# A change to a kernel

A Trainium2 kernel in raw Bass. Each change is traced through the code before it is run; then its result is given, and at the end why.

## The inputs

From the reference program:

~~~python
kernel_name = 'mk_flamingo_gated_d2_seqx_r4_3fc0b2'
~~~

The reference program's inputs, by name, type and shape:

~~~text
x: float32 [8, 112, 256]
ctx_1024: float32 [8, 375, 256]
mask_BxS_ik0: int32 [8, 112]
mask_BxS_ff1: float32 [8, 112]
mask_BxS2_ik0: int32 [8, 375]
g_xattn: float32 [2]
g_ffn: float32 [2]
L0_xattn_wq: float32 [256, 256]
L0_xattn_wk: float32 [256, 256]
L0_xattn_wv: float32 [256, 256]
L0_xattn_wo: float32 [256, 256]
L0_xattn_bq: float32 [256]
L0_xattn_bk: float32 [256]
L0_xattn_bv: float32 [256]
L0_xattn_bo: float32 [256]
L0_ffn_W: float32 [8, 256, 256]
L0_ffn_b: float32 [8, 256]
L0_ffn_Wg: float32 [8, 256]
L0_ffn_bg: float32 [8]
L1_xattn_Ws: float32 [256, 256]
L1_xattn_W: float32 [256, 256]
L1_xattn_w: float32 [256, 1]
L1_xattn_b: float32 [1, 256]
L1_xattn_Wcw: float32 [1, 256]
L1_xattn_bcw: float32 [1]
L1_xattn_Wcb: float32 [1, 256]
L1_xattn_bcb: float32 [1]
L1_ffn_mosa_router_w: float32 [256, 8]
L1_ffn_mosa_wqkv: float32 [256, 8, 192]
L1_ffn_mosa_wo: float32 [512, 256]
L1_ffn_dense_wqkv: float32 [256, 8, 192]
L1_ffn_dense_wo: float32 [512, 256]
~~~

## The kernel

This version passes the check below. Parts that the changes do not touch are left out, as marked.

~~~python
import concourse.bass as bass
from concourse import mybir
from contextlib import ExitStack
F32 = mybir.dt.float32
I32 = mybir.dt.int32
U32 = mybir.dt.uint32
ALU = mybir.AluOpType
ACT = mybir.ActivationFunctionType
AX_X = mybir.AxisListType.X
B, T, D = 8, 112, 256
TC = 375
DC = D // 128
PAIRS = B // 2
KT = 125
NKT = TC // KT
H0, DH0, PAD0 = 16, 16, 32
NE = 8
NH, HP = 8, 64
ROT = 32
KSEL = T // 8
CH = 16
NCH = -(-TC // CH)
TCP = NCH * CH
FRONT = TCP - TC
TCS = TCP + CH
NPAIRS = B * NCH // 2
NSTEPS = 2 * NPAIRS
SEG = 8
POOL_ROWS = 5
RING = 4
LOWEST = -3.4028234663852886e38
MASKED = -1e30
CONST = {}
# ... lines 34 to 38 left out
NCONST = _at
class Attention:
# ... lines 41 to 57 left out
    def tile(self, g):
        return self.score_sb[0:T, g % RING, 0:self.nh * self.keys]
    def heads(self, g):
        return self.tile(g).rearrange("p (h k) -> p h k", h=self.nh)
    def tensor(self, pe, i, scores, values, after):
        n = self.nh * self.nkt
        def do_scores(g):
            pe.wait_ge(self.scores_taken[g % 2], i * (self.tiles // 2) + g // 2)
            scores(g, self.score_ps[g % 2]).then_inc(self.scores_full, 1)
        def do_transposes(g):
            pe.wait_ge(self.probs_ready, i * self.tiles + g + 1)
            pe.wait_ge(self.probsT_taken[g % 2], i * (self.tiles // 2) + g // 2)
            for j in range(n):
                last = pe.transpose(self.probsT_ps[g % 2][0:self.kt, j * T:(j + 1) * T],
                                    self.tile(g)[:, j * self.kt:(j + 1) * self.kt], self.ident[0:T, 0:T])
            last.then_inc(self.probsT_full[g % RING], 1)
# ... lines 74 to 82 left out
    def vector(self, dve, i, mask, after):
        def first(g):
            dve.wait_ge(self.scores_full, i * self.tiles + g + 1)
            dve.wait_ge(self.probsT_full[g % RING], i * (self.tiles // RING) + g // RING)
            ps = self.score_ps[g % 2][0:T, 0:self.nh * self.keys].rearrange("p (h k) -> p h k", h=self.nh)
            dve.tensor_tensor(self.heads(g), ps, mask(g), ALU.add).then_inc(self.scores_taken[g % 2], 1)
            dve.wait_ge(self.scores_taken[g % 2], i * (self.tiles // 2) + g // 2 + 1)
            dve.tensor_reduce(self.max_sb[0:T, g % RING, 0:self.nh], self.heads(g), AX_X, ALU.max)\
               .then_inc(self.max_ready, 1)
        def second(g):
            dve.wait_ge(self.exp_ready, i * self.tiles + g + 1)
            dve.tensor_reduce(self.sum_sb[0:T, g % RING, 0:self.nh], self.heads(g), AX_X, ALU.add)\
               .then_inc(self.sum_ready, 1)
            dve.wait_ge(self.sum_ready, i * self.tiles + g + 1)
            dve.reciprocal(self.recip_sb[0:T, g % RING, 0:self.nh], self.sum_sb[0:T, g % RING, 0:self.nh])\
               .then_inc(self.recip_ready, 1)
# ... lines 99 to 106 left out
        def shift(g):
            before(g)
            pool.wait_ge(self.max_ready, i * self.tiles + g + 1)
            m = self.max_sb[0:T, g % RING, 0:self.nh].unsqueeze(2).to_broadcast([T, self.nh, self.keys])
            pool.tensor_tensor(self.heads(g), self.heads(g), m, ALU.subtract).then_inc(self.shifted, 1)
        def divide(g):
            pool.wait_ge(self.recip_ready, i * self.tiles + g + 1)
            r = self.recip_sb[0:T, g % RING, 0:self.nh].unsqueeze(2).to_broadcast([T, self.nh, self.keys])
            pool.tensor_tensor(self.heads(g), self.heads(g), r, ALU.mult).then_inc(self.probs_ready, 1)
# ... lines 116 to 122 left out
    def scalar(self, act, i, after):
        def exp(g):
            act.wait_ge(self.shifted, i * self.tiles + g + 1)
            act.activation(self.tile(g), self.tile(g), ACT.Exp, scale=self.scale).then_inc(self.exp_ready, 1)
        def take(g):
            act.wait_ge(self.probsT_full[g % RING], i * (self.tiles // RING) + g // RING + 1)
            act.wait_ge(self.values_done[g % 2], i * (self.tiles // 2) + g // 2)
            cols = self.nh * self.nkt * T
            act.activation(self.probsT_sb[g % 2][0:self.kt, 0:cols], self.probsT_ps[g % 2][0:self.kt, 0:cols],
                           ACT.Copy).then_inc(self.probsT_taken[g % 2], 1)
        for g in range(RING):
            exp(g)
# ... lines 135 to 139 left out
class Chain:
    def __init__(self, eng, sem, i, per, scratch=None):
        self.eng, self.sem, self.base, self.per, self.n, self.scratch = eng, sem, i * per, per, 0, scratch
    def __call__(self, ins, carry=False):
        self.n += 1
        ins.then_inc(self.sem, 1)
        self.eng.wait_ge(self.sem, self.base + self.n)
        if carry:
            self.eng.memset(self.scratch, 0.0)
    def end(self):
        assert self.n == self.per, (self.n, self.per)
def flamingo_kernel(nc, a, out):
    ctx = ExitStack()
    with ctx:
        scope = [ctx]
        def sb(name, shape, dt=F32):
            return scope[-1].enter_context(nc.sbuf_tensor(name, shape, dt))
        def stage_buffers():
            scope.append(ExitStack())
        def end_stage_buffers():
            scope.pop().close()
        sems = {}
        def sem(name):
            if name not in sems:
                sems[name] = ctx.enter_context(nc.semaphore(name))
            return sems[name]
        X = sb("X", [T, B, D])
        XN = [sb(f"XN{u}", [T, D]) for u in range(2)]
# ... lines 168 to 170 left out
        XT = [sb(f"XT{u}", [128, DC, T]) for u in range(2)]
        CT = [sb(f"CT{u}", [128, DC, TC]) for u in range(2)]
# ... lines 173 to 175 left out
        scratch = sb("scratch", [T, 1])
        var_eps = sb("var_eps", [T, 2, 2])
        ps = [ctx.enter_context(nc.psum_tensor(f"bank{n}", [128, 512], F32)) for n in range(8)]
        def const(name, rows=128):
            lo, hi = CONST[name]
            return consts[0:rows, lo:hi]
# ... lines 182 to 202 left out
        G = [sb(f"G{u}", [T, NE]) for u in range(2)]
        GT = [sb(f"GT{u}", [NE, T]) for u in range(2)]
        Y = sb("Y", [T, D])
# ... lines 206 to 214 left out
        XNA = sb("XNA", [T, B, D])
        live = sb("live", [1, 4, B, NCH])
        span = sb("span", [1, 8, B])
        steps_of = sb("steps_of", [1, 2, NSTEPS], I32)
        pairs_of = sb("pairs_of", [1, 2], I32)
        wqkv1 = sb("wqkv1", [128, DC, 3 * NH * HP])
        wo1 = sb("wo1", [128, 4, D])
# ... lines 222 to 233 left out
        KBD = [sb(f"KBD{u}", [128, H0 * KT]) for u in range(2)]
        V0 = [sb(f"V0{u}", [128, NKT, H0, PAD0]) for u in range(2)]
        MB = [sb(f"MB{u}", [T, TC]) for u in range(2)]
        O0 = sb("O0", [128, 4 * T])
        QBD = [sb(f"QBD{s}", [128, T]) for s in range(2)]
        end_stage_buffers()
        stage_buffers()
        FT = sb("FT", [128, DC, B * T])
        TT = sb("TT", [128, DC, B * TCS])
        H = [sb(f"H{v}", [128, DC, CH, T]) for v in range(2)]
        R = [sb(f"R{v}", [128, 4 * T]) for v in range(2)]
        RHO = sb("RHO", [T, B * TCS])
        weighed = [sb(f"weighed{u}", [T, 2, TC]) for u in range(2)]
        W = [sb(f"W{u}", [T, D]) for u in range(2)]
        soft = sb("soft", [T, 7, B])
        E = [sb(f"E{u}", [T, TC]) for u in range(2)]
# ... lines 250 to 253 left out
        RA = sb("RA", [T, 2, NH, ROT])
        RB = sb("RB", [T, 2, NH, ROT])
# ... lines 256 to 259 left out
        SC = sb("SC", [NH, B, T])
# ... lines 261 to 263 left out
        IDX = sb("IDX", [NH, B, KSEL])
        VAL = sb("VAL", [NH, B, KSEL])
        BD = sb("BD", [NH, NH, T])
        POSC = sb("POSC", [T, NH])
        GATE = sb("GATE", [T, NH])
        POSB = sb("POSB", [T, NH, T])
        OH = sb("OH", [T, NH, B, KSEL])
        OHB = sb("OHB", [T, B, NH, KSEL])
        MM = sb("MM", [T, NH, T])
        XG = sb("XG", [128, DC, NH, B, KSEL])
        CS = sb("CS", [T, NH, 2 * ROT])
        POSN = sb("POSN", [T, B])
        Z = sb("Z", [T, NH, D])
        Z2 = sb("Z2", [T, B, D])
        OHR = [sb(f"OHR{u}", [T, T]) for u in range(2)]
# ... lines 279 to 304 left out
        def link(dve, ins):
            steps["n"] += 1
            ins.then_inc(dve_step, 1)
            dve.wait_ge(dve_step, steps["n"])
        def layer_norm(dve, pair, n, taken):
            for u in range(2):
                dve.bn_stats(bn[:, u, :], X[:, bass.ds(2 * pair + u, 1), :]).then_inc(ln_step, 1)
            dve.wait_ge(ln_step, n * 4 + 2)
            dve.memset(scratch[:, :], 0.0)
# ... lines 314 to 322 left out
        def layer_norm_root(pool, n):
            pool.wait_ge(stats_ready, n + 1)
            pool.tensor_tensor(rstd[:, :], var_eps[:, 0, :], var_eps[:, 1, :], ALU.pow).then_inc(rstd_ready, 1)
        def transpose_xn(pe, b, n, u, bank, full):
            pe.wait_ge(xn_ready, n + 1)
            for c in range(DC):
                last = pe.transpose(bank[:, c * T:(c + 1) * T], XN[u][:, c * 128:(c + 1) * 128], ident[0:T, 0:T])
            last.then_inc(full, 1)
        def cross0(nkt):
# ... lines 332 to 338 left out
            AT, BT = 1 + kturns, 1 + nkt
# ... lines 340 to 346 left out
            def sync(sp):
                for u in range(2):
                    sp.dma_start(CT[u][:, :, :], a["ctxT"][:, :, u * TC:(u + 1) * TC]).then_inc(ctx0_in[u], 16)
                with sp.Fori(1, PAIRS) as i:
                    for u in range(2):
                        sp.wait_ge(b_full, (i - 1) * (2 * BT) + (u + 1) * BT)
                        sp.dma_start(CT[u][:, :, :], a["ctxT"][:, :, bass.ds((2 * i + u) * TC, TC)])\
                          .then_inc(ctx0_in[u], 16)
            def tensor(pe):
                with pe.Fori(0, PAIRS) as i:
                    for u in range(2):
                        b = 2 * i + u
                        at, bt = i * (2 * AT) + u * AT, i * (2 * BT) + u * BT
                        pe.wait_ge(a_taken, at)
                        transpose_xn(pe, b, b, u, ps[0], a_full)
                        pe.wait_ge(a_taken, at + 1)
                        pe.wait_ge(b_taken, bt)
                        for e in range(DC):
# ... lines 365 to 369 left out
                        for k in range(kturns):
                            pe.wait_ge(a_taken, at + 1 + k)
                            es = range(DC) if nkt == 1 else [k]
                            for j, e in enumerate(es):
# ... lines 374 to 413 left out
                    def after(g):
                        u, j = g // per, g % per
                        if j == per - 1:
                            b = 2 * i + u
                            pe.wait_ge(o_taken, b + 1)
                            pe.wait_ge(y_taken, b)
                            for q in range(4):
                                pe.matmul(ps[3][0:T, 0:D], O0[:, q * T:(q + 1) * T], wo0[:, q, :],
                                          start=(q == 0), stop=False)
                            pe.matmul(ps[3][0:T, 0:D], const("ones")[0:1, 0:T], bo0[:, :], start=False, stop=True)\
                              .then_inc(y_full, 1)
                    att.tensor(pe, i, scores, values, after)
            def scalar(act):
                with act.Fori(0, PAIRS) as i:
                    for u in range(2):
                        at = i * (2 * AT) + u * AT
                        act.wait_ge(a_full, at + 1)
                        act.activation(XT[u][:, :, :].rearrange("p c t -> p (c t)"), ps[0][:, 0:DC * T], ACT.Copy)\
                           .then_inc(a_taken, 1)
                        for k in range(kturns):
                            act.wait_ge(a_full, at + 2 + k)
                            es = range(DC) if nkt == 1 else [k]
                            for j, e in enumerate(es):
# ... lines 437 to 439 left out
                    def after(g):
                        if g % per == per - 1:
                            b = 2 * i + g // per
                            act.wait_ge(att.values_done[g % 2], i * (tiles // 2) + g // 2 + 1)
                            act.wait_ge(y_full, b)
                            act.activation(O0[:, :], ps[2][:, 0:4 * T], ACT.Copy).then_inc(o_taken, 1)
                    att.scalar(act, i, after)
            def vector(dve):
                with dve.Fori(0, PAIRS) as i:
# ... lines 449 to 465 left out
                    def mask(g):
                        if g % per == 0:
                            dve.wait_ge(mask_ready, 2 * i + g // per + 1)
                        return MB[g // per][:, 0:keys].unsqueeze(1).to_broadcast([T, nh, keys])
                    def after(g):
                        if g % per == per - 1:
                            b = 2 * i + g // per
                            dve.wait_ge(y_full, b + 1)
                            xb = X[:, bass.ds(b, 1), :].rearrange("p o d -> p (o d)")
                            dve.scalar_tensor_tensor(xb, ps[3][0:T, 0:D], tanh_gates[:, 0:1], xb,
                                                     ALU.mult, ALU.add).then_inc(y_taken, 1)
                        if g == per - 1:
                            layer_norm(dve, (i + 1) & (PAIRS - 1), i + 1,
                                       lambda: dve.wait_ge(a_full, i * (2 * AT) + AT + 1))
                    att.vector(dve, i, mask, after)
            def gpsimd(pool):
# ... lines 482 to 492 left out
                    def before(g):
                        if nkt == 1:
                            return
                        u, head = g // per, g % per
                        if head == 0:
                            pool.wait_ge(b_taken, i * (2 * BT) + u * BT + 1)
                        pool.wait_ge(att.scores_taken[g % 2], i * (tiles // 2) + g // 2)
                        pool.tensor_tensor(QBD[g % 2][:, :], QT0[u][:, head // 8, :],
                                           const("headmask")[:, head % 8:head % 8 + 1].to_broadcast([128, T]), ALU.mult)\
                            .then_inc(qbd_ready, 1)
                    def after(g):
                        if g == per - 1:
                            layer_norm_root(pool, i + 1)
# ... lines 506 to 544 left out
        def experts_scalar(act):
            with act.Fori(0, PAIRS) as i:
# ... lines 547 to 554 left out
                for u in range(2):
                    b = 2 * i + u
                    act.wait_ge(m_gt_full, b + 1)
                    act.activation(GT[u][:, :], ps[6][0:NE, 0:T], ACT.Copy).then_inc(m_gt_taken, 1)
        def experts_vector(dve):
            dve.wait_ge(consts_in, 16)
            with dve.Fori(0, PAIRS) as i:
                chain = Chain(dve, m_step, i, 2 * 7 + 2 * 5, scratch[:, :])
                for u in range(2):
# ... lines 564 to 566 left out
                    dve.wait_ge(m_logit_taken, b + 1)
                    dve.tensor_reduce(router[:, 0, 0:1], logit[:, :], AX_X, ALU.max, negate=True).then_inc(m_neg_max, 1)
                    dve.wait_ge(m_exp, b + 1)
                    chain(dve.reciprocal(router[:, 0, 2:3], router[:, 0, 1:2]))
# ... lines 571 to 578 left out
                    dve.wait_ge(m_gates, b + 1)
                layer_norm(dve, (i + 1) & (PAIRS - 1), PAIRS + i + 1, lambda: dve.wait_ge(m_a_full, 2 * i + 2))
                for u in range(2):
                    b = 2 * i + u
# ... lines 583 to 602 left out
        def experts_gpsimd(pool):
            with pool.Fori(0, PAIRS) as i:
                layer_norm_root(pool, PAIRS + i + 1)
# ... lines 606 to 613 left out
        c_added_v, c_added_p = sem("c_added_v"), sem("c_added_p")
        c_tanh = sem("c_tanh")
        c_dotted = sem("c_dotted")
        c_r_taken = sem("c_r_taken")
        c_rT_full = sem("c_rT_full")
        c_rho = sem("c_rho")
# ... lines 620 to 625 left out
        steps_set = sem("steps_set")
        def prepare_steps(dve):
# ... lines 628 to 634 left out
            for part in range(B // DC):
                link(dve, dve.tensor_copy(padded[:, :, FRONT:TCP], qmask_i[0:1, DC * part:DC * (part + 1), :]))
                link(dve, dve.tensor_reduce(live[:, 0, DC * part:DC * (part + 1), :],
                                            padded.rearrange("p b (c k) -> p b c k", k=CH), AX_X, ALU.max,
                                            apply_absolute_value=True))
            link(dve, dve.tensor_scalar(live[:, 1, :, :], live[:, 0, :, :], 0.0, None, ALU.is_gt))
            link(dve, dve.tensor_scalar(live[:, 2, 0, :], key, -1.0, float(NCH), ALU.mult, ALU.add))
# ... lines 642 to 650 left out
                                             ALU.mult, ALU.add))
            link(dve, dve.tensor_tensor(span[:, 4, :], span[:, 5, :], span[:, 3, :], ALU.subtract))
            link(dve, dve.tensor_tensor(span[:, 0, :], span[:, 2, :], span[:, 4, :], ALU.subtract))
            link(dve, dve.tensor_scalar(span[:, 0, :], span[:, 0, :], float(CH), None, ALU.mult))
            link(dve, dve.tensor_scalar(span[:, 1, :], index[:, 0:B], float(TCS), None, ALU.mult))
            link(dve, dve.tensor_tensor(span[:, 6, :], span[:, 0, :], span[:, 1, :], ALU.add))
            link(dve, dve.tensor_copy(span[:, 7, 0:1], span[:, 6, 0:1]))
            link(dve, dve.tensor_tensor(span[:, 7, 1:B], span[:, 6, 1:B], span[:, 6, 0:B - 1], ALU.subtract))
            started = free[:, 0:B * NSTEPS].rearrange("p (b s) -> p b s", b=B)
            link(dve, dve.tensor_tensor(started, index[:, 0:NSTEPS].unsqueeze(1).to_broadcast([1, B, NSTEPS]),
                                        span[:, 4, :].unsqueeze(2).to_broadcast([1, B, NSTEPS]), ALU.is_ge))
            total = free[:, B * NSTEPS:(B + 1) * NSTEPS]
            link(dve, dve.tensor_reduce(total, started.rearrange("p b s -> p s b"), AX_X, ALU.add))
            link(dve, dve.tensor_scalar(steps_of[:, 1, :], total, float(T), -float(T), ALU.mult, ALU.add))
            link(dve, dve.tensor_tensor(started, started, span[:, 7, :].unsqueeze(2).to_broadcast([1, B, NSTEPS]),
                                        ALU.mult))
            link(dve, dve.tensor_reduce(total, started.rearrange("p b s -> p s b"), AX_X, ALU.add))
            link(dve, dve.scalar_tensor_tensor(steps_of[:, 0, :], index[:, 0:NSTEPS], float(CH), total,
                                               ALU.mult, ALU.add))
            link(dve, dve.tensor_scalar(total[:, 0:NPAIRS], index[:, 0:NPAIRS], 2.0, span[:, 5, B - 1:B],
                                        ALU.mult, ALU.is_lt))
            link(dve, dve.tensor_reduce(span[:, 0, 0:1], total[:, 0:NPAIRS], AX_X, ALU.add))
            link(dve, dve.tensor_copy(pairs_of[:, 0:1], span[:, 0, 0:1]))
            dve.tensor_scalar(pairs_of[:, 1:2], span[:, 0, 0:1], -1.0, 0.0, ALU.add, ALU.max).then_inc(steps_set, 1)
            dve.wait_ge(steps_set, 1)
            dve.wait_ge(weights_c_in, 16 * 6)
            for e in range(DC):
# ... lines 678 to 682 left out
            ins.then_inc(reps_ready, 1)
        def steps_loop(eng, pair, last=None):
            pairs = eng.value_load(pairs_of[0:1, 0:1], min_val=0, max_val=NPAIRS)
            with eng.If(pairs > 0):
                pair(0, True)
            with eng.Fori(0, NPAIRS // SEG) as g:
                with eng.If(pairs > g * SEG + 1):
                    with eng.Fori(0, SEG) as k:
                        with eng.If(pairs > g * SEG + k + 1):
                            pair((g * SEG + k + 1).with_bounds(min_val=1, max_val=NPAIRS - 1), False)
            if last is not None:
                final = eng.value_load(pairs_of[0:1, 1:2], min_val=0, max_val=NPAIRS - 1)
                with eng.If(pairs > 0):
                    last(final + 1)
        def step_at(eng, table, j, v):
            return eng.value_load(steps_of[0:1, table, bass.ds(2 * j + v, 1)],
                                  min_val=0, max_val=(B * TCS - CH, (B - 1) * T)[table])
        def additive_sync(sp):
            sp.wait_ge(x_updated, B)
            for u in range(2):
                sp.dma_start(CT[u][:, :, :], a["ctxT"][:, :, u * TC:(u + 1) * TC]).then_inc(ctx1_in[u], 16)
            with sp.Fori(1, PAIRS) as i:
                for u in range(2):
                    sp.wait_ge(c_t_full, 4 * (i - 1) + 2 * u + 2)
                    sp.dma_start(CT[u][:, :, :], a["ctxT"][:, :, bass.ds((2 * i + u) * TC, TC)]).then_inc(ctx1_in[u], 16)
            for u in range(2):
                sp.wait_ge(c_t_full, 4 * (PAIRS - 1) + 2 * u + 2)
                sp.dma_start(CT[u][:, :, :], a["ctxT"][:, :, u * TC:(u + 1) * TC]).then_inc(ctx1_in[u], 16)
            with sp.Fori(1, PAIRS) as i:
                for u in range(2):
                    sp.wait_ge(c_ctx_used, 2 * (i - 1) + u + 1)
                    sp.dma_start(CT[u][:, :, :], a["ctxT"][:, :, bass.ds((2 * i + u) * TC, TC)]).then_inc(ctx1_in[u], 16)
        def additive_tensor(pe):
            pe.wait_ge(weights_c_in, 16 * 6)
# ... lines 717 to 737 left out
            pe.wait_ge(reps_ready, 1)
            pe.wait_ge(steps_set, 1)
            def back(j, v):
                pe.wait_ge(c_r_taken, 2 * j + v - 1)
                for k in range(4):
                    last = pe.transpose(ps[6 + v][0:T, k * 128:(k + 1) * 128], R[v][:, k * T:(k + 1) * T], ident)
                last.then_inc(c_rT_full, 1)
            def pair(j, first):
                for v in range(2):
                    if not first:
                        back(j, v)
                    for e in range(DC):
                        pe.wait_ge(c_tanh, 4 * j + 2 * v + e + 1)
                        for q in range(4):
                            last = pe.matmul(ps[4 + v][32 * q:32 * q + 32, 0:4 * T], w1_rep[:, e, :],
                                             H[v][:, e, 4 * q:4 * q + 4, :].rearrange("p k t -> p (k t)"),
                                             start=(e == 0), stop=(e == DC - 1))
                        last.then_inc(c_dotted, 1)
            steps_loop(pe, pair, lambda pairs: (back(pairs, 0), back(pairs, 1)))
            pe.wait_ge(c_f_taken, B)
# ... lines 758 to 768 left out
        def additive_scalar(act):
            act.wait_ge(c_padded, 3)
            act.wait_ge(steps_set, 1)
            with act.Fori(0, PAIRS) as i:
                for u in range(2):
# ... lines 774 to 776 left out
                       .then_inc(c_a_taken, 1)
                    for e in range(DC):
                        act.wait_ge(c_t_full, 2 * b + 1 + e)
                        act.activation(TT[:, e, bass.ds(b * TCS + FRONT, TC)], ps[2 + e][:, 0:TC], ACT.Copy)\
                           .then_inc(c_t_taken[e], 1)
            def pair(j, first):
                for v in range(2):
                    for e in range(DC):
                        act.wait_ge(c_added_v, 4 * j + 2 * v + e + 1)
                        act.wait_ge(c_added_p, 4 * j + 2 * v + e + 1)
                        h = H[v][:, e, :, :].rearrange("p k t -> p (k t)")
                        act.activation(h, h, ACT.Tanh).then_inc(c_tanh, 1)
            steps_loop(act, pair)
            act.wait_ge(c_neg_max, 1)
            with act.Fori(0, PAIRS) as i:
                for u in range(2):
                    b = 2 * i + u
                    act.wait_ge(c_wb_taken[u], i)
                    act.activation(E[u][:, :], RHO[:, bass.ds(b * TCS + FRONT, TC)], ACT.Exp, bias=soft[:, 0, bass.ds(b, 1)],
                                   accum_out=soft[:, 1, bass.ds(b, 1)]).then_inc(c_exp, 1)
            act.wait_ge(c_shares, 1)
            for k in range(2):
                act.activation(soft[:, 5 + k, :], soft[:, 3 + k, :], ACT.Tanh, bias=bcwb[:, k:k + 1]).then_inc(c_ws, 1)
        def add_halves(eng, j, first, v, rows, done):
            at, fat = step_at(eng, 0, j, v), step_at(eng, 1, j, v)
            lo, n = rows
            for e in range(DC):
                if not first:
                    eng.wait_ge(c_dotted, 4 * j + 2 * v + e - 3)
                t = TT[:, e, bass.ds(at + lo, n)].unsqueeze(2).to_broadcast([128, n, T])
                f = FT[:, e, bass.ds(fat, T)].unsqueeze(1).to_broadcast([128, n, T])
                eng.tensor_tensor(H[v][:, e, lo:lo + n, :], t, f, ALU.add).then_inc(done, 1)
            return at
        def additive_vector(dve):
            dve.wait_ge(c_padded, 3)
            def project(i, end):
                for u in range(2):
                    b = 2 * i + u
                    dve.tensor_scalar(RHO[:, bass.ds(b * TCS + FRONT, TC)],
                                      qmask_i[:, bass.ds(b, 1), :].rearrange("p o k -> p (o k)"),
                                      -MASKED, MASKED, ALU.mult, ALU.add).then_inc(c_penalty, 1)
                    dve.wait_ge(c_f_full, b + 1)
                    for e in range(DC):
                        last = dve.tensor_scalar(FT[:, e, bass.ds(b * T, T)], ps[1][:, e * T:(e + 1) * T], bf1[:, e:e + 1],
                                                 None, ALU.add)
                    last.then_inc(c_f_taken, 1)
                if not end:
                    layer_norm(dve, i + 1, 2 * PAIRS + i + 1,
                               lambda: (dve.wait_ge(c_a_full, 2 * i + 2), dve.wait_ge(c_kept, 2 * i + 2)))
            with dve.Fori(0, PAIRS - 1) as i:
                project(i, False)
            project(PAIRS - 1, True)
            dve.wait_ge(c_f_taken, B)
            dve.wait_ge(c_penalty, B)
            for e in range(DC):
                dve.wait_ge(c_t_taken[e], B)
            def take(j, v):
                dve.wait_ge(c_dotted, 4 * j + 2 * v - 2)
                dve.tensor_copy(R[v][:, :], ps[4 + v][:, 0:4 * T]).then_inc(c_r_taken, 1)
            def keep(j, v):
                at = step_at(dve, 0, j - 1, v)
                r = RHO[:, bass.ds(at, CH)].rearrange("p (q k) -> p k q", q=4)
                dve.wait_ge(c_rT_full, 2 * j + v - 1)
                dve.tensor_tensor(r, ps[6 + v][0:T, :].rearrange("p (k q r) -> p k q r", k=4, q=4)[:, :, :, 0],
                                  r, ALU.add).then_inc(c_rho, 1)
            def pair(j, first):
                for v in range(2):
                    if not first:
                        take(j, v)
                    add_halves(dve, j, first, v, (0, CH - POOL_ROWS), c_added_v)
                    if not first:
                        keep(j, v)
            def end(pairs):
                for v in range(2):
                    take(pairs, v)
                for v in range(2):
                    keep(pairs, v)
            steps_loop(dve, pair, end)
            pairs = dve.value_load(pairs_of[0:1, 0:1], min_val=0, max_val=NPAIRS)
            dve.wait_ge(c_rho, 2 * pairs)
            rho = RHO[:, :].rearrange("p (b k) -> p b k", b=B)[:, :, FRONT:TCP]
            dve.tensor_reduce(soft[:, 0, :], rho, AX_X, ALU.max, negate=True).then_inc(c_neg_max, 1)
            with dve.Fori(0, PAIRS) as i:
                for u in range(2):
# ... lines 861 to 867 left out
                for u in range(2):
                    dve.wait_ge(c_wb_taken[u], i + 1)
                dve.tensor_copy(soft[:, 3:5, bass.ds(2 * i, 2)].rearrange("p k u -> p u k"), share[:, :, :])                   .then_inc(c_shared, 1)
                dve.wait_ge(c_shared, i + 1)
            chain = Chain(dve, c_step, 0, 1)
# ... lines 873 to 890 left out
            update(0)
            layer_norm(dve, 0, 3 * PAIRS, lambda: dve.wait_ge(c_a_full, B))
            with dve.Fori(1, PAIRS) as i:
                update(i)
        def additive_gpsimd(pool):
# ... lines 896 to 899 left out
            def keep_xn(i):
                for u in range(2):
                    b = 2 * i + u
                    pool.wait_ge(xn_ready, 4 * PAIRS + b + 1)
                    pool.tensor_copy(XNA[:, bass.ds(b, 1), :].rearrange("p o d -> p (o d)"), XN[u][:, :]).then_inc(c_kept, 1)
# ... lines 905 to 908 left out
            pool.wait_ge(c_f_taken, B)
            for e in range(DC):
                pool.wait_ge(c_t_taken[e], B)
            steps_loop(pool, lambda j, first: [add_halves(pool, j, first, v, (CH - POOL_ROWS, POOL_ROWS), c_added_p)
                                               for v in range(2)])
            layer_norm_root(pool, 3 * PAIRS)
        PER1 = 2
        dense = Attention(sem, "d", att_bufs, 2 * PER1, 4, T, T, HP ** -0.5)
# ... lines 917 to 923 left out
        d_y_full = sem("d_y_full")
        def rotate(eng, qk, cos, sin, step, base, done):
            h = ROT // 2
            ins = eng.tensor_tensor(RA[:, :, :, :], qk[:, :, :, 0:ROT], cos, ALU.mult)
            ins.then_inc(step, 1)
            for r in range(2):
                eng.tensor_tensor(RB[:, :, :, r * h:(r + 1) * h], qk[:, :, :, (1 - r) * h:(2 - r) * h],
                                  sin[:, :, :, r * h:(r + 1) * h], ALU.mult).then_inc(step, 1)
            eng.wait_ge(step, base + 3)
            eng.tensor_tensor(qk[:, :, :, 0:ROT], RA[:, :, :, :], RB[:, :, :, :], ALU.add).then_inc(done, 1)
        def transpose_qk(pe, qk, full, taken, at):
            for k in range(2):
                pe.wait_ge(taken, at + k)
                for q in range(4):
                    last = pe.transpose(ps[0][:, q * T:(q + 1) * T],
                                        qk[:, k, 2 * q:2 * q + 2, :].rearrange("p h d -> p (h d)"), ident[0:T, 0:T])
                last.then_inc(full, 1)
        def take_qk(act, qt, kbd, full, taken, at):
            act.wait_ge(full, at + 1)
            act.activation(qt[:, :, :].rearrange("p q t -> p (q t)"), ps[0][:, 0:4 * T], ACT.Copy).then_inc(taken, 1)
            act.wait_ge(full, at + 2)
            for k in range(2):
                last = act.activation(kbd[64 * k:64 * k + 64, :, k * T:(k + 1) * T],
                                      ps[0][64 * k:64 * k + 64, 0:4 * T].rearrange("p (q t) -> p q t", q=4), ACT.Copy)
            last.then_inc(taken, 1)
        def pair_scores(pe, bank, qt, kbd, first, n):
            for k in range(n):
                last = pe.matmul(bank[0:T, k * 2 * T:(k + 1) * 2 * T], qt[:, first + k, :], kbd[:, first + k, :],
                                 start=True, stop=True)
            return last
        def pair_values(pe, v, probsT, first, n):
            for k in range(n):
                head = first + k
                r = 64 * (head % 2)
                last = pe.matmul(ps[3][r:r + 64, (head // 2) * T:(head // 2 + 1) * T], v[:, head * HP:(head + 1) * HP],
                                 probsT[0:T, k * T:(k + 1) * T], start=True, stop=True)
            return last
# ... lines 961 to 986 left out
                def scores(g, bank):
                    u, j = g // PER1, g % PER1
                    if j == 0:
                        pe.wait_ge(d_a_taken, 3 * (2 * i + u) + 3)
                    return pair_scores(pe, bank, QT1[u], KBD1[u], 2 * j, 2)
                def values(g, probsT):
                    u, j = g // PER1, g % PER1
                    if j == 0:
                        pe.wait_ge(d_o_taken, 2 * i + u)
                    return pair_values(pe, V1[u], probsT, 4 * j, 4)
                def after(g):
                    u, j = g // PER1, g % PER1
                    if j == PER1 - 1:
                        b = 2 * i + u
                        pe.wait_ge(d_o_taken, b + 1)
                        pe.wait_ge(x_updated, 3 * B + b)
                        pe.wait_ge(d_v_taken, 4 * i + 4)
                        for q in range(4):
                            last = pe.matmul(ps[2][0:T, 0:D], O1[:, q * T:(q + 1) * T], wo1[:, q, :],
                                             start=(q == 0), stop=(q == 3))
                        last.then_inc(d_y_full, 1)
                dense.tensor(pe, i, scores, values, after)
        def dense_scalar(act):
            act.wait_ge(d_zeroed, 2)
            with act.Fori(0, PAIRS) as i:
# ... lines 1012 to 1021 left out
                def after(g):
                    if g % PER1 == PER1 - 1:
                        b = 2 * i + g // PER1
                        act.wait_ge(dense.values_done[g % 2], i * PER1 + g // 2 + 1)
                        act.wait_ge(d_y_full, b)
                        act.activation(O1[:, :], ps[3][:, 0:4 * T], ACT.Copy).then_inc(d_o_taken, 1)
                dense.scalar(act, i, after)
        def dense_vector(dve):
            with dve.Fori(0, PAIRS) as i:
# ... lines 1031 to 1037 left out
                def mask(g):
                    return const("causal", T).unsqueeze(1).to_broadcast([T, 4, T])
                def after(g):
                    if g % PER1 == PER1 - 1:
                        b = 2 * i + g // PER1
                        dve.wait_ge(d_y_full, b + 1)
                        xb = X[:, bass.ds(b, 1), :].rearrange("p o d -> p (o d)")
                        dve.scalar_tensor_tensor(xb, ps[2][0:T, 0:D], tanh_gates[:, 3:4], xb, ALU.mult, ALU.add)\
                           .then_inc(x_updated, 1)
                    if g == 0:
                        layer_norm(dve, (i + 1) & (PAIRS - 1), 3 * PAIRS + i + 1,
                                   lambda: (dve.wait_ge(d_a_full, 6 * i + 6), dve.wait_ge(d_kept, 2 * i + 2)))
                dense.vector(dve, i, mask, after)
        def dense_gpsimd(pool):
# ... lines 1052 to 1063 left out
                def after(g):
                    if g == 0:
                        layer_norm_root(pool, 3 * PAIRS + i + 1)
# ... lines 1067 to 1085 left out
        z_rows = nc.dram_tensor("z_rows", (T, NH, D), F32, kind="Internal").ap()
        def mosa_sync(sp):
            sp.wait_ge(o_z_taken, NH)
            sp.dma_start(z_rows, Z[:, :, :]).then_inc(o_z_out, 16)
            sp.wait_ge(o_z_out, 16)
            by_head = z_rows.rearrange("(b j) n d -> n j b d", b=B)
            for n in range(NH):
                sp.dma_start(Z2[n * KSEL:(n + 1) * KSEL, :, :], by_head[n]).then_inc(o_z_in, 16)
            with sp.Fori(0, B) as b:
                sp.wait_ge(x_updated, 4 * B + b + 1)
                sp.dma_start(out[bass.ds(b, 1), :, :].rearrange("o t d -> t (o d)"),
                             X[:, bass.ds(b, 1), :].rearrange("p o d -> p (o d)")).then_inc(stored, 16)
            sp.wait_ge(stored, 16 * B)
# ... lines 1099 to 1196 left out
            def each(step):
                for b in range(B):
                    last = step(b)
                chain(last)
# ... lines 1201 to 1252 left out
        def mosa_gpsimd(pool):
            pool.wait_ge(o_cs_taken, 1)
            pool.wait_ge(o_qkv_taken, 4)
            cos = CS[:, :, 0:ROT].unsqueeze(1).to_broadcast([T, 2, NH, ROT])
            sin = CS[:, :, ROT:2 * ROT].unsqueeze(1).to_broadcast([T, 2, NH, ROT])
            rotate(pool, QK1[0][:, :, :, :], cos, sin, o_rope_step, 0, o_roped)
            mosa.gpsimd(pool, PAIRS, lambda g: None, lambda g: None)
        narrow, wide = cross0(1), cross0(NKT)
        SYNC, PE_, ACT_, DVE_, POOL_ = range(5)
        def cross0_on(eng, which):
            eng.wait_ge(wide_set, 1)
            flag = eng.value_load(wide_i[0:1, 0:1], min_val=0, max_val=2)
            with eng.If(flag == 0):
                narrow[which](eng)
            with eng.Else():
                wide[which](eng)
# ... lines 1269 to 1312 left out
        def _(act):
            act.wait_ge(small_in, 32)
            act.activation(tanh_gates[:, :], gates[:, :], ACT.Tanh).then_inc(tanh_ready, 1)
            act.wait_ge(weights0_in, 16 * 7)
            cross0_on(act, ACT_)
            experts_scalar(act)
            additive_scalar(act)
            dense_scalar(act)
            mosa_scalar(act)
# ... lines 1322 to 1346 left out
        def _(pool):
            pool.memset(zeros[:, :], 0.0)
            for u in range(2):
                last = pool.memset(V0[u][:, :, :, :], 0.0)
            last.then_inc(zeroed, 1)
            layer_norm_root(pool, 0)
            pool.wait_ge(consts_in, 16)
            cross0_on(pool, POOL_)
            experts_gpsimd(pool)
            additive_gpsimd(pool)
            dense_gpsimd(pool)
            mosa_gpsimd(pool)
# ... lines 1359 to 1361 left out
    def rows(w):
        return np.ascontiguousarray(w.reshape(w.shape[0] // 128, 128, -1).transpose(1, 0, 2))
# ... lines 1364 to 1400 left out
    def put(name, v):
        lo, hi = CONST[name]
        c[:v.shape[0], lo:hi] = v
# ... lines 1404 to 1421 left out
def kernel(**inputs):
# ... lines 1423 to 1427 left out
    for name, v in layout(inputs).items():
        v = np.ascontiguousarray(v)
        arrays["in_" + name] = v
        args[name] = nc.dram_tensor("in_" + name, v.shape, mybir.dt.from_np(v.dtype), kind="ExternalInput").ap()
    out = nc.dram_tensor("out", (B, T, D), F32, kind="ExternalOutput").ap()
# ... lines 1433 to 1436 left out
~~~

## The check

Each version is built for the chip and then run in the instruction-level simulator with its race detector on. The run must end, and the outputs must be finite and agree with the reference within bounds. A version can fail by a data race, a semaphore race, a deadlock, NaN or inf, wrong values, a read of memory that it has not written, or a refusal by the build. The simulator fills memory that was never written with NaN and refuses most reads of bytes that still belong to an earlier tile. The race detector takes semaphore waits and drains, with what follows from them, as order. Queue order serves between TensorE's matmuls and transposes, except in the row-tile case below; on another engine it does not order a compute instruction's write after an earlier compute instruction's read, whatever the distance. It also counts as data races, when nothing orders them, two engines on one PSUM bank and 32-partition quadrant, reads included; two matmuls from different row tiles of one tiling mode into one bank and quadrant; and two Pool instructions in which different Q7 cores both read or both write the same 16 partitions, the cores being counted from each operand's start partition. A wait on an engine's compute instruction covers its earlier compute instructions. Most reads of SBUF or PSUM bytes last written under another tensor's name are refused, padding included.

## Change 1, to the kernel above

~~~diff
--- before.py
+++ after.py
@@ -19,14 +19,12 @@
 ROT = 32
 KSEL = T // 8
 CH = 16
-NCH = -(-TC // CH)
-TCP = NCH * CH
+NCH = -(-TC // (2 * CH))
+TCP = NCH * 2 * CH
 FRONT = TCP - TC
-TCS = TCP + CH
-NPAIRS = B * NCH // 2
-NSTEPS = 2 * NPAIRS
+NPAIRS = B * NCH
 SEG = 8
-POOL_ROWS = 5
+POOL_ROWS = 6
 RING = 4
 LOWEST = -3.4028234663852886e38
 MASKED = -1e30
@@ -215,7 +213,7 @@
         XNA = sb("XNA", [T, B, D])
         live = sb("live", [1, 4, B, NCH])
         span = sb("span", [1, 8, B])
-        steps_of = sb("steps_of", [1, 2, NSTEPS], I32)
+        steps_of = sb("steps_of", [1, 2, NPAIRS], I32)
         pairs_of = sb("pairs_of", [1, 2], I32)
         wqkv1 = sb("wqkv1", [128, DC, 3 * NH * HP])
         wo1 = sb("wo1", [128, 4, D])
@@ -239,10 +237,10 @@
         end_stage_buffers()
         stage_buffers()
         FT = sb("FT", [128, DC, B * T])
-        TT = sb("TT", [128, DC, B * TCS])
+        TT = sb("TT", [128, DC, B * TCP])
         H = [sb(f"H{v}", [128, DC, CH, T]) for v in range(2)]
         R = [sb(f"R{v}", [128, 4 * T]) for v in range(2)]
-        RHO = sb("RHO", [T, B * TCS])
+        RHO = sb("RHO", [T, B * TCP])
         weighed = [sb(f"weighed{u}", [T, 2, TC]) for u in range(2)]
         W = [sb(f"W{u}", [T, D]) for u in range(2)]
         soft = sb("soft", [T, 7, B])
@@ -635,7 +633,7 @@
             for part in range(B // DC):
                 link(dve, dve.tensor_copy(padded[:, :, FRONT:TCP], qmask_i[0:1, DC * part:DC * (part + 1), :]))
                 link(dve, dve.tensor_reduce(live[:, 0, DC * part:DC * (part + 1), :],
-                                            padded.rearrange("p b (c k) -> p b c k", k=CH), AX_X, ALU.max,
+                                            padded.rearrange("p b (c k) -> p b c k", k=2 * CH), AX_X, ALU.max,
                                             apply_absolute_value=True))
             link(dve, dve.tensor_scalar(live[:, 1, :, :], live[:, 0, :, :], 0.0, None, ALU.is_gt))
             link(dve, dve.tensor_scalar(live[:, 2, 0, :], key, -1.0, float(NCH), ALU.mult, ALU.add))
@@ -651,27 +649,24 @@
                                              ALU.mult, ALU.add))
             link(dve, dve.tensor_tensor(span[:, 4, :], span[:, 5, :], span[:, 3, :], ALU.subtract))
             link(dve, dve.tensor_tensor(span[:, 0, :], span[:, 2, :], span[:, 4, :], ALU.subtract))
-            link(dve, dve.tensor_scalar(span[:, 0, :], span[:, 0, :], float(CH), None, ALU.mult))
-            link(dve, dve.tensor_scalar(span[:, 1, :], index[:, 0:B], float(TCS), None, ALU.mult))
+            link(dve, dve.tensor_scalar(span[:, 0, :], span[:, 0, :], 2.0 * CH, None, ALU.mult))
+            link(dve, dve.tensor_scalar(span[:, 1, :], index[:, 0:B], float(TCP), None, ALU.mult))
             link(dve, dve.tensor_tensor(span[:, 6, :], span[:, 0, :], span[:, 1, :], ALU.add))
             link(dve, dve.tensor_copy(span[:, 7, 0:1], span[:, 6, 0:1]))
             link(dve, dve.tensor_tensor(span[:, 7, 1:B], span[:, 6, 1:B], span[:, 6, 0:B - 1], ALU.subtract))
-            started = free[:, 0:B * NSTEPS].rearrange("p (b s) -> p b s", b=B)
-            link(dve, dve.tensor_tensor(started, index[:, 0:NSTEPS].unsqueeze(1).to_broadcast([1, B, NSTEPS]),
-                                        span[:, 4, :].unsqueeze(2).to_broadcast([1, B, NSTEPS]), ALU.is_ge))
-            total = free[:, B * NSTEPS:(B + 1) * NSTEPS]
+            started = free[:, 0:B * NPAIRS].rearrange("p (b s) -> p b s", b=B)
+            link(dve, dve.tensor_tensor(started, index[:, 0:NPAIRS].unsqueeze(1).to_broadcast([1, B, NPAIRS]),
+                                        span[:, 4, :].unsqueeze(2).to_broadcast([1, B, NPAIRS]), ALU.is_ge))
+            total = free[:, B * NPAIRS:(B + 1) * NPAIRS]
             link(dve, dve.tensor_reduce(total, started.rearrange("p b s -> p s b"), AX_X, ALU.add))
             link(dve, dve.tensor_scalar(steps_of[:, 1, :], total, float(T), -float(T), ALU.mult, ALU.add))
-            link(dve, dve.tensor_tensor(started, started, span[:, 7, :].unsqueeze(2).to_broadcast([1, B, NSTEPS]),
+            link(dve, dve.tensor_tensor(started, started, span[:, 7, :].unsqueeze(2).to_broadcast([1, B, NPAIRS]),
                                         ALU.mult))
             link(dve, dve.tensor_reduce(total, started.rearrange("p b s -> p s b"), AX_X, ALU.add))
-            link(dve, dve.scalar_tensor_tensor(steps_of[:, 0, :], index[:, 0:NSTEPS], float(CH), total,
+            link(dve, dve.scalar_tensor_tensor(steps_of[:, 0, :], index[:, 0:NPAIRS], 2.0 * CH, total,
                                                ALU.mult, ALU.add))
-            link(dve, dve.tensor_scalar(total[:, 0:NPAIRS], index[:, 0:NPAIRS], 2.0, span[:, 5, B - 1:B],
-                                        ALU.mult, ALU.is_lt))
-            link(dve, dve.tensor_reduce(span[:, 0, 0:1], total[:, 0:NPAIRS], AX_X, ALU.add))
-            link(dve, dve.tensor_copy(pairs_of[:, 0:1], span[:, 0, 0:1]))
-            dve.tensor_scalar(pairs_of[:, 1:2], span[:, 0, 0:1], -1.0, 0.0, ALU.add, ALU.max).then_inc(steps_set, 1)
+            link(dve, dve.tensor_copy(pairs_of[:, 0:1], span[:, 5, B - 1:B]))
+            dve.tensor_scalar(pairs_of[:, 1:2], span[:, 5, B - 1:B], -1.0, 0.0, ALU.add, ALU.max).then_inc(steps_set, 1)
             dve.wait_ge(steps_set, 1)
             dve.wait_ge(weights_c_in, 16 * 6)
             for e in range(DC):
@@ -694,9 +689,9 @@
                 final = eng.value_load(pairs_of[0:1, 1:2], min_val=0, max_val=NPAIRS - 1)
                 with eng.If(pairs > 0):
                     last(final + 1)
-        def step_at(eng, table, j, v):
-            return eng.value_load(steps_of[0:1, table, bass.ds(2 * j + v, 1)],
-                                  min_val=0, max_val=(B * TCS - CH, (B - 1) * T)[table])
+        def pair_at(eng, table, j):
+            return eng.value_load(steps_of[0:1, table, bass.ds(j, 1)],
+                                  min_val=0, max_val=(B * TCP - 2 * CH, (B - 1) * T)[table])
         def additive_sync(sp):
             sp.wait_ge(x_updated, B)
             for u in range(2):
@@ -777,42 +772,46 @@
                        .then_inc(c_a_taken, 1)
                     for e in range(DC):
                         act.wait_ge(c_t_full, 2 * b + 1 + e)
-                        act.activation(TT[:, e, bass.ds(b * TCS + FRONT, TC)], ps[2 + e][:, 0:TC], ACT.Copy)\
+                        act.activation(TT[:, e, bass.ds(b * TCP + FRONT, TC)], ps[2 + e][:, 0:TC], ACT.Copy)\
                            .then_inc(c_t_taken[e], 1)
+            def take(j, v):
+                act.wait_ge(c_dotted, 4 * j + 2 * v - 2)
+                act.activation(R[v][:, :], ps[4 + v][:, 0:4 * T], ACT.Copy).then_inc(c_r_taken, 1)
             def pair(j, first):
                 for v in range(2):
+                    if not first:
+                        take(j, v)
                     for e in range(DC):
                         act.wait_ge(c_added_v, 4 * j + 2 * v + e + 1)
                         act.wait_ge(c_added_p, 4 * j + 2 * v + e + 1)
                         h = H[v][:, e, :, :].rearrange("p k t -> p (k t)")
                         act.activation(h, h, ACT.Tanh).then_inc(c_tanh, 1)
-            steps_loop(act, pair)
+            steps_loop(act, pair, lambda pairs: (take(pairs, 0), take(pairs, 1)))
             act.wait_ge(c_neg_max, 1)
             with act.Fori(0, PAIRS) as i:
                 for u in range(2):
                     b = 2 * i + u
                     act.wait_ge(c_wb_taken[u], i)
-                    act.activation(E[u][:, :], RHO[:, bass.ds(b * TCS + FRONT, TC)], ACT.Exp, bias=soft[:, 0, bass.ds(b, 1)],
+                    act.activation(E[u][:, :], RHO[:, bass.ds(b * TCP + FRONT, TC)], ACT.Exp, bias=soft[:, 0, bass.ds(b, 1)],
                                    accum_out=soft[:, 1, bass.ds(b, 1)]).then_inc(c_exp, 1)
             act.wait_ge(c_shares, 1)
             for k in range(2):
                 act.activation(soft[:, 5 + k, :], soft[:, 3 + k, :], ACT.Tanh, bias=bcwb[:, k:k + 1]).then_inc(c_ws, 1)
-        def add_halves(eng, j, first, v, rows, done):
-            at, fat = step_at(eng, 0, j, v), step_at(eng, 1, j, v)
-            lo, n = rows
-            for e in range(DC):
-                if not first:
-                    eng.wait_ge(c_dotted, 4 * j + 2 * v + e - 3)
-                t = TT[:, e, bass.ds(at + lo, n)].unsqueeze(2).to_broadcast([128, n, T])
-                f = FT[:, e, bass.ds(fat, T)].unsqueeze(1).to_broadcast([128, n, T])
-                eng.tensor_tensor(H[v][:, e, lo:lo + n, :], t, f, ALU.add).then_inc(done, 1)
-            return at
+        def add_halves(eng, j, first, lo, n, done):
+            at, features = pair_at(eng, 0, j), pair_at(eng, 1, j)
+            for v in range(2):
+                for e in range(DC):
+                    if not first:
+                        eng.wait_ge(c_dotted, 4 * j + 2 * v + e - 3)
+                    t = TT[:, e, bass.ds(at + v * CH + lo, n)].unsqueeze(2).to_broadcast([128, n, T])
+                    f = FT[:, e, bass.ds(features, T)].unsqueeze(1).to_broadcast([128, n, T])
+                    eng.tensor_tensor(H[v][:, e, lo:lo + n, :], t, f, ALU.add).then_inc(done, 1)
         def additive_vector(dve):
             dve.wait_ge(c_padded, 3)
             def project(i, end):
                 for u in range(2):
                     b = 2 * i + u
-                    dve.tensor_scalar(RHO[:, bass.ds(b * TCS + FRONT, TC)],
+                    dve.tensor_scalar(RHO[:, bass.ds(b * TCP + FRONT, TC)],
                                       qmask_i[:, bass.ds(b, 1), :].rearrange("p o k -> p (o k)"),
                                       -MASKED, MASKED, ALU.mult, ALU.add).then_inc(c_penalty, 1)
                     dve.wait_ge(c_f_full, b + 1)
@@ -830,28 +829,18 @@
             dve.wait_ge(c_penalty, B)
             for e in range(DC):
                 dve.wait_ge(c_t_taken[e], B)
-            def take(j, v):
-                dve.wait_ge(c_dotted, 4 * j + 2 * v - 2)
-                dve.tensor_copy(R[v][:, :], ps[4 + v][:, 0:4 * T]).then_inc(c_r_taken, 1)
-            def keep(j, v):
-                at = step_at(dve, 0, j - 1, v)
-                r = RHO[:, bass.ds(at, CH)].rearrange("p (q k) -> p k q", q=4)
-                dve.wait_ge(c_rT_full, 2 * j + v - 1)
-                dve.tensor_tensor(r, ps[6 + v][0:T, :].rearrange("p (k q r) -> p k q r", k=4, q=4)[:, :, :, 0],
-                                  r, ALU.add).then_inc(c_rho, 1)
+            def keep(j):
+                at = pair_at(dve, 0, j - 1)
+                for v in range(2):
+                    r = RHO[:, bass.ds(at + v * CH, CH)].rearrange("p (q k) -> p k q", q=4)
+                    dve.wait_ge(c_rT_full, 2 * j + v - 1)
+                    dve.tensor_tensor(r, ps[6 + v][0:T, :].rearrange("p (k q r) -> p k q r", k=4, q=4)[:, :, :, 0],
+                                      r, ALU.add).then_inc(c_rho, 1)
             def pair(j, first):
-                for v in range(2):
-                    if not first:
-                        take(j, v)
-                    add_halves(dve, j, first, v, (0, CH - POOL_ROWS), c_added_v)
-                    if not first:
-                        keep(j, v)
-            def end(pairs):
-                for v in range(2):
-                    take(pairs, v)
-                for v in range(2):
-                    keep(pairs, v)
-            steps_loop(dve, pair, end)
+                add_halves(dve, j, first, 0, CH - POOL_ROWS, c_added_v)
+                if not first:
+                    keep(j)
+            steps_loop(dve, pair, keep)
             pairs = dve.value_load(pairs_of[0:1, 0:1], min_val=0, max_val=NPAIRS)
             dve.wait_ge(c_rho, 2 * pairs)
             rho = RHO[:, :].rearrange("p (b k) -> p b k", b=B)[:, :, FRONT:TCP]
@@ -909,8 +898,7 @@
             pool.wait_ge(c_f_taken, B)
             for e in range(DC):
                 pool.wait_ge(c_t_taken[e], B)
-            steps_loop(pool, lambda j, first: [add_halves(pool, j, first, v, (CH - POOL_ROWS, POOL_ROWS), c_added_p)
-                                               for v in range(2)])
+            steps_loop(pool, lambda j, first: add_halves(pool, j, first, CH - POOL_ROWS, POOL_ROWS, c_added_p))
             layer_norm_root(pool, 3 * PAIRS)
         PER1 = 2
         dense = Attention(sem, "d", att_bufs, 2 * PER1, 4, T, T, HP ** -0.5)
~~~

### Trace

1. Hunks in order.
- Constants: `NCH` is now ceil(375/32), `TCP = NCH * 2 * CH`; `TCS` and `NSTEPS` go; `NPAIRS = B * NCH`; `POOL_ROWS` goes from 5 to 6.
- `steps_of` becomes [1, 2, NPAIRS].
- `TT` and `RHO` shrink to a pitch of `TCP` per batch.
- `prepare_steps`: mask groups of 32; tables per pair; `pairs_of` comes straight from `span[:, 5, B-1:B]`.
- `step_at` becomes `pair_at`, with bounds for `B * TCP - 2 * CH`.
- `additive_scalar`: `TT` and `RHO` offsets; new `take(j, v)` on ScalarE reads ps[4+v], writes `R[v]`, increments `c_r_taken`.
- `add_halves`: loads the offsets once, and loops over v inside.
- `additive_vector`: `take` is gone; `keep(j)` handles both v after all the adds of the pair.
- `additive_gpsimd`: one `add_halves` call per pair.

2. Constants. 375/32 rounds up to 12, so `NCH` = 12, `TCP` = 384, `FRONT` = 9, `NPAIRS` = 96. Before, they were 24, 384, 9 and 96. `live` is [1,4,8,12], and the reduce over `k=2 * CH` yields 384/32 = 12 groups. The shapes agree. `NPAIRS // SEG` stays 12.

3. Tables. `total` and `started` need 9 * 96 = 864 elements of `free`, where 9 * 192 = 1728 fitted. For batch b the offset is (first - exclusive prefix) * 32 + 384 b + 32 j. With the last group 11 of batch 7 it is 2688 + 352 = 3040, and `B * TCP - 2 * CH` = 3072 - 32 = 3040. Does `at + v * CH + lo + n` leave `TT`? At most 3040 + 16 + 16 = 3072, the exact end of a row. The feature offset is at most 7 * 112 = 784, equal to the bound. Entries past the count are never loaded, because `pairs > g * SEG + k + 1` guards each trip.

4. `pairs_of`. The old count was the number of i with 2i below `span[:, 5, B-1]`, so that element is the total of steps; in units of 32 it is the total of pairs. Both reads follow linked writes, and `steps_set` is incremented by the last instruction. The first copy is linked too. Part of the computation of `span` is left out.

5. Padding. The lines that fill the `FRONT` columns of `TT` and `RHO` (behind `c_padded`) are left out. They are not in the diff, and no guess is made at them. The `rho` view with k = 384 and slice 9:384 divides exactly.

6. `H` reuse. DVE writes rows 0 to 9 and Pool rows 10 to 15, disjoint. For j=1, v=0, e=0 the wait is `c_dotted` >= 1, which is the matmul group (0,0,0), the last reader of that half. For j=1, v=1, e=1 it is 4, the group (0,1,1). The middle trip j=5, v=1, e=0 waits for 19 = 4*4 + 2 + 1. The count is right.

7. `take` against ps[4+v]. At j=1, v=0 ACT waits for `c_dotted` >= 2, both e groups of pair 0. At v=1 it waits for 4. Can PE overwrite ps[4] while ACT reads? PE first waits in `back(1, 0)` for `c_r_taken` >= 1, which is exactly that take. At `back(1, 1)` it needs 2. That side is closed. Operands: ACT reads fp32 PSUM and writes SBUF, 448 columns, inside one bank; the Trainium skill's PSUM page allows ScalarE to read it.

8. `take` against `R[v]`. Take (2,0) overwrites R[0], which `back(1, 0)` read. It waits for `c_dotted` >= 6, meaning the groups (1,0,0) and (1,0,1). PE issues these after the transposes of `back(1, 0)`, and a wait on them covers the earlier PE work. For v=1, `c_dotted` >= 8 likewise follows `back(1, 1)`. No hazard on R.

9. Removed from DVE: the old `take` incremented `c_r_taken` on the same engine that ran `keep`. What else did that increment guarantee? `back(j, v)` writes ps[6+v][0:T], and `keep` reads ps[6+v]. The sole printed wait in `back` is `pe.wait_ge(c_r_taken, 2 * j + v - 1)`. Before, take (2,0) on DVE came after keep (1,0) on DVE, so the wait for 3 also covered the read of ps[6] by keep (1,0). Now the increment comes from ACT.

10. Follow the first reuse, with pairs at least 2.
- PE `back(1, 0)` writes ps[6] and raises `c_rT_full` to 1; `back(1, 1)` raises it to 2.
- DVE pair 1: four adds bring `c_added_v` to 8, then `keep(1)` waits for `c_rT_full` >= 1 and reads ps[6], then ps[7].
- ACT pair 1: the tanh instructions need `c_added_v` up to 8 and the Pool counterpart up to 8. The `c_added_v` increments precede `keep(1)` in DVE's program.
- PE pair 1: matmuls for v=0 bring `c_dotted` to 6.
- ACT take (2,0) waits for `c_dotted` >= 6 and raises `c_r_taken` to 3.
- PE `back(2, 0)` waits for `c_r_taken` >= 3 and writes ps[6].

Does any link of that chain come after the read in `keep(1)`? The adds of pair 2 on DVE would, but ACT performs take (2,0) before its first wait on `c_added_v` >= 9. Pool never waits on `c_rho`. PE does not wait on it in the loop either; DVE waits on it once, after the loop. So the write of bank 6 by `back(2, 0)` and the read of bank 6 by `keep(1)` have no order.

11. Is v=1 equally exposed? Within pair 2 PE runs matmuls for v=0 before `back(2, 1)`, and these wait for `c_tanh` >= 9, which needs `c_added_v` >= 9. DVE issues that add after `keep(1)`; under the check's rule that a wait covers earlier instructions, ps[7] is ordered there. In the final call both backs run together: `back(pairs, 0)` and `back(pairs, 1)` have no matmul between, so both banks lack the order against `keep(pairs - 1)`.

12. Does a short run escape? With exactly 2 pairs the loop gives pair 1, and `last` gives `back(2, 0)`, the same conflict. Only a single pair avoids it, and eight batches of masks give more than one unless nearly all are empty. On a middle trip, j=40, `back(41, 0)` waits for `c_r_taken` >= 81, while `keep(40)` follows only adds up to 164; the pattern repeats.

13. The remaining places. `c_rT_full` waits 2j+v-1 match one increment per back. Counts of `c_rho` reach 2 * pairs. ACT's and PE's waits form no cycle: take j needs only the matmuls of j-1. `RHO` columns of different pairs are disjoint. The pow in `layer_norm_root` is untouched.

14. Weighing. Tables, bounds, counts, R and ps[4]/ps[5] hold. The fault is the lost order on bank 6: a TensorE write against a VectorE read of the same bank and quadrants, with no semaphore path. The Trainium skill's PSUM page asks for a guard per bank and quadrant, and the race detector works from waits, so it should report this at the first reuse. Stale or overwritten values could follow only behind it. The forecast is a data race.

Verdict before the run: it fails with a data race (chance of passing: 5 in 100).

### Result

The version failed with a data race.

~~~text
PsumBankConflict: PSUM bank conflict (core 0): PE WRITE(bank6) and the earlier DVE READ(bank6) both use PSUM bank 6, partitions 0-31, and nothing orders them: the earlier instruction is DVE instruction #522 and engine PE is only synchronized with DVE instructions through #521.
Prior Instruction I-3970 : DVE TensorTensor out=[dt.float32@RHO_set:R[DVE_tmp_3973][[3072, 112], [1, 4], [4, 4]]] in=[dt.float32@bank6_set:[[512, 112], [32, 16]], dt.float32@RHO_set:R[DVE_tmp_3973][[3072, 112], [1, 4], [4, 4]]] op=AluOpType.add  update:S[c_rho]++1
Current Instruction I-1296 :  PE Matmult wait:S[c_r_taken]>=R[PE_tmp_1293] out=[dt.float32@bank6_set:[[512, 112], [1, 128]]] in=[dt.float32@consts_set:[[1160, 128], [1, 128]], dt.float32@R0_set:[[448, 128], [1, 112]]] start_tensor_calc=True stop_tensor_calc=True is_transpose=True tile_size=(128, 128) tile_position=(0, 0) 
~~~

## Trying a fix

Steps 9 to 11 found this: the PE Matmult behind c_r_taken is a transpose of `back`, and DVE #522 is the bank6 read in `keep`. `back` needs its own wait on c_rho, covering both reads of `keep(j - 1)`; step 11's last call exposes bank 7 too.

~~~diff
--- before.py
+++ after.py
@@ -735,4 +735,5 @@
             def back(j, v):
                 pe.wait_ge(c_r_taken, 2 * j + v - 1)
+                pe.wait_ge(c_rho, 2 * j - 2)
                 for k in range(4):
                     last = pe.transpose(ps[6 + v][0:T, k * 128:(k + 1) * 128], R[v][:, k * T:(k + 1) * T], ident)
~~~

After `keep(j - 1)` the count of c_rho is 2 * (j - 1), so the wait orders both banks, also in the last call; at j = 1 it is zero, never negative. No cycle arises: `keep(j - 1)` needs only transposes of `back(j - 1, v)`, already issued. Increments of `keep(j)` follow the wait of `back(j, 0)` through c_rT_full. What remains is a second fault, likely in left-out padding or later bank use; a pass is expected. Chance of passing: 88 in 100.

The patched version passed the check.

The run confirms that the wait on `c_rho` in `back` removes the reported conflict; the patched version was not run on a chip. It cures the fault and keeps `take` on ScalarE. It orders slightly more than bank 6 needs: `back(j, 0)` also waits for bank 7's read. "needs only transposes" is false: `keep(j - 1)` also stands behind adds that wait for `c_dotted` up to 4j - 4, already issued. The forecast's padding doubt guessed at left-out lines.

## Why change 1 failed

The rule comes from the check: two engines on one PSUM bank and 32-partition quadrant need an order that waits or drains supply. Before the change, DVE's program order put take (2,0) after keep (1,0), so its increment of `c_r_taken` covered the read as well.

The Trainium skill's PSUM page says the chip does not arbitrate: overlap raises `PSUM_COLLISION` and readers mostly get wrong data. A late read could also find the next pair's values. So the outputs can be wrong on a chip (not run there).

The trace in hindsight. The forecast was right. Steps 9 and 10 decided it: they asked what else the old increment on DVE guaranteed, and found nothing behind the new one that follows the read.

Step 11's order for ps[7] inside the loop and its exposure in the final call recount correctly, but the message shows only bank 6. Step 4 rests in part on left-out `span` lines and step 5 on left-out padding lines; step 12's remark on the masks is a guess about inputs, and its "Only a single pair avoids it" leaves out zero pairs, which avoid it too. Step 13's "take j needs only the matmuls of j-1" covers the wait in `take` alone: on ACT, take (j,1) also stands behind the tanh instructions of pair j for v=0, which need that pair's adds. These need only work of earlier pairs, so there is still no cycle. The patched version passes with the tables and bounds unchanged, which settles the doubts about tables and padding for the inputs of the check.

To carry over. When an instruction that increments a semaphore moves to another engine, list every earlier access of the old engine that the semaphore's waiters also relied on, and check for each buffer reused behind that wait whether the new increment or another wait still orders the access before the reuse. Where none does, add one.
